# A change to a kernel

A Trainium2 kernel in raw Bass. Each change is traced through the code before it is run; then its result is given, and at the end why.

## The inputs

The reference program's inputs, by name, type and shape:

~~~text
dense_ctx: float32 [1024, 16]
ids: int32 [1024, 32]
tbl_0: float32 [12500, 32]
tbl_1: float32 [125000, 32]
tbl_2: float32 [125000, 32]
tbl_3: float32 [12500, 32]
tbl_4: float32 [1250, 32]
tbl_5: float32 [125000, 32]
tbl_6: float32 [1250, 32]
tbl_7: float32 [1000, 32]
tbl_8: float32 [1000, 32]
tbl_9: float32 [12500, 32]
tbl_10: float32 [1000, 32]
tbl_11: float32 [1000, 32]
tbl_12: float32 [12500, 32]
tbl_13: float32 [1250, 32]
tbl_14: float32 [1000, 32]
tbl_15: float32 [1250, 32]
tbl_16: float32 [1000, 32]
tbl_17: float32 [125000, 32]
tbl_18: float32 [1250, 32]
tbl_19: float32 [1250, 32]
tbl_20: float32 [125000, 32]
tbl_21: float32 [1000, 32]
tbl_22: float32 [125000, 32]
tbl_23: float32 [1250, 32]
tbl_24: float32 [1000, 32]
tbl_25: float32 [12500, 32]
tbl_26: float32 [1000, 32]
tbl_27: float32 [1250, 32]
tbl_28: float32 [1250, 32]
tbl_29: float32 [1250, 32]
tbl_30: float32 [1250, 32]
tbl_31: float32 [125000, 32]
W_top1: float32 [272, 512]
b_top1: float32 [512]
W_top2: float32 [512, 256]
b_top2: float32 [256]
W_top3: float32 [256, 1]
L0_rec_W0: float32 [1024, 128]
L0_rec_W1: float32 [4096, 128]
~~~

## The kernel

This version passes the check below. Parts that the changes do not touch are left out, as marked.

~~~python
import concourse.bass as bass
from concourse import mybir
from contextlib import ExitStack
import itertools
F32 = mybir.dt.float32
I32 = mybir.dt.int32
ALU = mybir.AluOpType
ACT = mybir.ActivationFunctionType
P = 128
N_FIELDS = 32
DIM = 32
NQ = 4
HALF = 16
SUB = 8
PAIRS = 28
THIRD = 32
MORE = 16
RTC = 2 * P + MORE
RAB = HALF * HALF
ONES = 16
SLOTS = 59
Y1T = 7
# ... lines 23 to 41 stand in the diff
    B = out.shape[0]
    ND, H1, H2 = dense_t.shape[0], w_top1.shape[2], w_top2.shape[2]
    TILES = B // P
    UNITS = 4
    UG = 8
    GROUPS = 8
    TRIOS = 3
    SLOTS_TILE = UNITS * TRIOS
# ... lines 50 to 55 stand in the diff
    KT = 56
    ctx = ExitStack()
    with ctx:
        def sb(name, shape, dt=F32):
            return ctx.enter_context(nc.sbuf_tensor(name, shape, dt))
        def ps(name, shape):
            return ctx.enter_context(nc.psum_tensor(name, shape, F32))
        def sem(name):
            return ctx.enter_context(nc.semaphore(name))
        def view(t, at, dims):
            return bass.AP(t.tensor, t.offset + at, [list(t.ap[0])] + [list(d) for d in dims])
        ident = sb("ident", [P, P])
        idc = sb("idc", [P, TILES, P // NQ], I32)
        base = sb("base", [P, 1], I32)
        rows = sb("rows", [P, TILES, P // NQ], I32)
        sym = sb("sym", [P, RTC + RAB])
        y1w = sb("y1w", [P, Y1T, P])
        wt1 = sb("wt1", [P, 2, H1])
        wt1d = sb("wt1d", [P, H1])
        wt2 = sb("wt2", [P, N1, H2])
        dT = sb("dT", [P, B])
        vec = sb("vec", [P, N1 + 2 * N2])
# ... lines 78 to 90 stand in the diff
        h2 = sb("h2", [P, N2, P])
        y = [sb(f"y{i}", [1, P]) for i in range(2)]
        w1s = TS[1][:, 0:F, :]
# ... lines 94 to 101 stand in the diff
        M = ps("M", [P, N1, P])
        const_s = sem("const_s")
        table_loaded = sem("table_loaded")
        ids_loaded = sem("ids_loaded")
        w0_loaded = sem("w0_loaded")
        y1_loaded = sem("y1_loaded")
        w1_loaded = [sem(f"w1_loaded{i}") for i in range(W1P)]
        tower_loaded = sem("tower_loaded")
        rows_made = sem("rows_made")
        zeroed = sem("zeroed")
        ones_set = sem("ones_set")
        tower_zero = sem("tower_zero")
        sym_made = sem("sym_made")
        y1w_made = sem("y1w_made")
        wt3_made = sem("wt3_made")
        gathered = [[sem(f"gathered{i}{j}") for j in range(UNITS)] for i in range(2)]
        rt_made = sem("rt_made")
# ... lines 119 to 137 stand in the diff
        y1_kept = sem("y1_kept")
        l1_made = sem("l1_made")
        l1_kept = sem("l1_kept")
        l1_also = sem("l1_also")
        l2_made = sem("l2_made")
        l2_kept = sem("l2_kept")
        l2_also = sem("l2_also")
        y_made = sem("y_made")
        y_kept = sem("y_kept")
        y_stored = [sem(f"y_stored{i}") for i in range(2)]
        def wait(eng, s, value):
# ... lines 149 to 171 stand in the diff
            if k > 0 and j < KT // Y2_PER:
                return k - 1, range(Y2_PER * j, Y2_PER * j + Y2_PER)
            return None
        def tile_at(t, step):
            k, j = divmod(t, SLOTS_TILE)
# ... lines 177 to 182 stand in the diff
            eng.dma_start(idc[:, :, :], ids).then_inc(ids_loaded, 16)
            eng.dma_start(base[:, :], bases).then_inc(ids_loaded, 16)
            eng.dma_start(sym[:, :], w0_cols[0]).then_inc(w0_loaded, 16)
            eng.dma_start(raw, w0_cols[1]).then_inc(w0_loaded, 16)
            per = F // W1P
            for i in range(W1P):
                eng.dma_start(w1s[:, per * i:per * i + per, :], w1[:, per * i:per * i + per, :]).then_inc(w1_loaded[i], 16)
            eng.dma_start(y1w[:, :, :], w0_rows[0]).then_inc(y1_loaded, 16)
            eng.dma_start(raw_y1, w0_rows[1]).then_inc(y1_loaded, 16)
            eng.dma_start(wt1[:, :, :], w_top1).then_inc(tower_loaded, 16)
            eng.dma_start(wt2[:, :, :], w_top2).then_inc(tower_loaded, 16)
            eng.dma_start(vec[:, :], vec_in).then_inc(tower_loaded, 16)
            eng.wait_ge(tower_zero, 3)
            eng.dma_start(wt1d[0:ND, :], w_dense).then_inc(tower_loaded, 16)
            eng.dma_start(dT[0:ND, :], dense_t).then_inc(tower_loaded, 16)
            for k in range(TILES):
                eng.wait_ge(y_kept, k + 1)
                eng.dma_start(out[P * k:P * k + P, :].rearrange("b o -> o b"), y[k % 2][:, :]).then_inc(y_stored[k % 2], 16)
            for par in range(2):
                eng.wait_ge(y_stored[par], 16 * (TILES // 2))
        @block.gpsimd
        def _(eng):
            eng.memset(ident[:, :], 0.0).then_inc(const_s, 1)
            eng.wait_ge(const_s, 1)
            eng.affine_select(out=ident[:, :], in_=ident[:, :], compare_op=ALU.not_equal, fill=1.0,
                              base=0, pattern=[[-1, P]], channel_multiplier=1).then_inc(const_s, 1)
            eng.wait_ge(rows_made, 1)
            for k in range(TILES):
                par = k % 2
                for unit in range(UNITS):
                    wait(eng, et_made, UNITS * (k - 2) + unit + 1)
                    for g in range(UG * unit, UG * unit + UG):
                        eng.indirect_dma_start(emb[par][:, g, :], None, table,
                                               bass.IndirectOffsetOnAxis(rows[:, k, g:g + 1], 0))\
                           .then_inc(gathered[par][unit], 16)
        @block.scalar
        def _(eng):
            def copy(dst, src):
# ... lines 221 to 256 stand in the diff
                copy(C[:, 4 * q:4 * q + 4, :].rearrange("p a l -> p (a l)"), bank).then_inc(c_kept, 1)
            def y2_copy(k):
                eng.wait_ge(y2_made, k + 1)
                wait(eng, l1_made, k)
                copy(zf[:, 1, :], WA[:, 0:P]).then_inc(y2_kept, 1)
            def y1_copy(k):
                eng.wait_ge(y1_made, k + 1)
                wait(eng, l1_made, k)
                copy(zf[:, 0, :], M[:, 0, :]).then_inc(y1_kept, 1)
            def hidden1(k):
                eng.wait_ge(l1_made, k + 1)
                wait(eng, l2_made, k)
                for a in range(N1):
                    eng.activation(h1[:, a, :], M[:, a, :], ACT.Relu, bias=vec[:, a:a + 1]).then_inc(l1_kept, 1)
            def hidden2(k):
                eng.wait_ge(l2_made, k + 1)
                wait(eng, y_made, k)
                for a in range(N2):
                    eng.activation(h2[:, a, :], M[:, a, :], ACT.Relu, bias=vec[:, N1 + a:N1 + a + 1]).then_inc(l2_kept, 1)
            def y_copy(k):
                eng.wait_ge(y_made, k + 1)
                wait(eng, y_stored[k % 2], 16 * (k // 2))
                copy(y[k % 2][:, :], M[0:1, 0, :]).then_inc(y_kept, 1)
            eng.wait_ge(const_s, 2)
# ... lines 281 to 301 stand in the diff
                pieces = y2_range(t)
                if pieces is not None and pieces[1][-1] == KT - 1:
                    y2_copy(pieces[0])
                if tile_at(t, Y1_AT) is not None:
                    y1_copy(tile_at(t, Y1_AT))
                if tile_at(t, L1_AT) is not None:
                    hidden1(tile_at(t, L1_AT))
                if tile_at(t, L2_AT) is not None:
# ... lines 310 to 315 stand in the diff
                eng.wait_ge(l1_made, END + c + 1)
                eng.activation(h1[:, c, :], L1_BANKS[c], ACT.Relu, bias=vec[:, c:c + 1]).then_inc(l1_kept, 1)
            eng.wait_ge(l2_made, END + 1)
            eng.activation(h2[:, 0, :], L2_BANKS[0], ACT.Relu, bias=vec[:, N1:N1 + 1]).then_inc(l2_kept, 1)
            y_copy(END)
        @block.vector
        def _(eng):
            def add(dst, a, b, s):
                eng.tensor_tensor(dst, a, b, ALU.add).then_inc(s, 1)
            def rt(h, col, dims):
# ... lines 326 to 429 stand in the diff
                                      ALU.mult).then_inc(z_made, 1)
                    eng.tensor_copy(view(rest, MORE, [[THIRD, GROUPS], [1, HALF]]), field(0, [[F, GROUPS], [1, HALF]]))\
                       .then_inc(z_made, 1)
            def rest_copies(u, part):
                k, unit = divmod(u, UNITS)
                ts = TS[k % 2]
                eng.wait_ge(t3_made, u + 1)
# ... lines 437 to 450 stand in the diff
            every = view(base[:, :], 0, [[0, TILES * P // NQ]])
            eng.tensor_tensor(rows[:, :, :].rearrange("p k g -> p (k g)"), idc[:, :, :].rearrange("p k g -> p (k g)"),
                              every, ALU.add).then_inc(rows_made, 1)
            for part in (wt1d[:, :], dT[:, :], wt3[:, :, :]):
                eng.memset(part, 0.0).then_inc(tower_zero, 1)
            for part in (eblk[0][:, :, :, :], eblk[1][:, :, :, :], TS[0][:, REST1, :], TS[1][:, REST1, :], TH[:, :, MORE:]):
                eng.memset(part, 0.0).then_inc(zeroed, 1)
            eng.wait_ge(w0_loaded, 16 * 2)
            eng.tensor_tensor(sym[:, :], sym[:, :], raw, ALU.add).then_inc(sym_made, 1)
# ... lines 460 to 478 stand in the diff
            eng.wait_ge(l2_made, END)
            for c in range(1, N1, 2):
                eng.wait_ge(l1_made, END + c + 1)
                eng.tensor_scalar(h1[:, c, :], L1_BANKS[c], vec[:, c:c + 1], 0.0, ALU.add, ALU.max).then_inc(l1_also, 1)
            eng.wait_ge(y_made, END)
            eng.wait_ge(l2_made, END + 2)
            eng.tensor_scalar(h2[:, 1, :], L2_BANKS[1], vec[:, N1 + 1:N1 + 2], 0.0, ALU.add, ALU.max).then_inc(l2_also, 1)
        @block.tensor
        def _(eng):
            def w0_w1(h):
# ... lines 489 to 514 stand in the diff
                k, unit = divmod(u, UNITS)
                eng.wait_ge(gathered[k % 2][unit], 16 * UG * (k // 2 + 1))
                wait(eng, z_made, NZ * u)
                for q in range(2):
                    g = UG * unit + NQ * q
                    t = eng.transpose(ET[:, P * q:P * q + P], emb[k % 2][:, g:g + NQ, :].rearrange("p g d -> p (g d)"), ident[:, :])
                t.then_inc(et_made, 1)
            def triples(t):
                u, r = divmod(t, TRIOS)
                if r == 0:
                    eng.wait_ge(z_made, NZ * (u + 1))
# ... lines 526 to 554 stand in the diff
                    m.then_inc(y2_made, 1)
# ... lines 556 to 564 stand in the diff
                m.then_inc(y1_made, 1)
            def hidden1(k):
                eng.wait_ge(y1_kept, k + 1)
                eng.wait_ge(y2_kept, k + 1)
                eng.wait_ge(tower_loaded, 16 * 5)
                for a in range(N1):
                    cols = slice(P * a, P * a + P)
                    for c in range(2):
                        eng.matmul(M[:, a, :], wt1[:, c, cols], zf[:, c, :], start=(c == 0), stop=False)
                    m = eng.matmul(M[:, a, :], wt1d[:, cols], dT[:, P * k:P * k + P], start=False, stop=True)
                m.then_inc(l1_made, 1)
            def hidden2(k):
                eng.wait_ge(l1_kept, N1 * (k + 1))
                for a in range(N2):
                    cols = slice(P * a, P * a + P)
                    for c in range(N1):
                        m = eng.matmul(M[:, a, :], wt2[:, c, cols], h1[:, c, :], start=(c == 0), stop=(c == N1 - 1))
                m.then_inc(l2_made, 1)
            def result(k):
                eng.wait_ge(l2_kept, N2 * (k + 1))
                eng.wait_ge(wt3_made, 1)
                for a in range(N2):
                    m = eng.matmul(M[:, 0, :], wt3[:, a, :], h2[:, a, :], start=(a == 0), stop=(a == N2 - 1))
                m.then_inc(y_made, 1)
            def last_tile():
                second(END, range(KT - 14))
                first(END)
                second(END, range(KT - 14, KT))
                eng.wait_ge(y1_kept, TILES)
                for a in range(N1):
                    eng.matmul(L1_BANKS[a], wt1[:, 0, P * a:P * a + P], zf[:, 0, :], start=True, stop=False)
                for a in range(N1):
                    eng.matmul(L1_BANKS[a], wt1d[:, P * a:P * a + P], dT[:, P * END:P * END + P], start=False, stop=False)
                eng.wait_ge(y2_kept, TILES)
                for a in range(N1):
                    eng.matmul(L1_BANKS[a], wt1[:, 1, P * a:P * a + P], zf[:, 1, :], start=False, stop=True).then_inc(l1_made, 1)
                for c in range(N1):
                    if c % 2 == 0:
                        eng.wait_ge(l1_kept, N1 * END + c // 2 + 1)
                    else:
                        eng.wait_ge(l1_also, c // 2 + 1)
                    for a in range(N2):
                        m = eng.matmul(L2_BANKS[a], wt2[:, c, P * a:P * a + P], h1[:, c, :], start=(c == 0), stop=(c == N1 - 1))
                        if c == N1 - 1:
                            m.then_inc(l2_made, 1)
                eng.wait_ge(l2_kept, N2 * END + 1)
                eng.matmul(M[:, 0, :], wt3[:, 0, :], h2[:, 0, :], start=True, stop=False)
                eng.wait_ge(l2_also, 1)
                eng.matmul(M[:, 0, :], wt3[:, 1, :], h2[:, 1, :], start=False, stop=True).then_inc(y_made, 1)
            eng.wait_ge(const_s, 2)
# ... lines 615 to 628 stand in the diff
                        weights(2 * (t - C_AT) + q)
                if y2_range(t) is not None:
                    second(*y2_range(t))
                if tile_at(t, Y1_AT) is not None:
                    first(tile_at(t, Y1_AT))
                if tile_at(t, L1_AT) is not None:
                    hidden1(tile_at(t, L1_AT))
                if tile_at(t, L2_AT) is not None:
                    hidden2(tile_at(t, L2_AT))
                if tile_at(t, Y_AT) is not None:
                    result(tile_at(t, Y_AT))
            last_tile()
def kernel(**inputs):
    import numpy as np
    import concourse.bacc as bacc
    from concourse.bass_utils import run_bass_kernel_spmd
    F = N_FIELDS
    ids = np.asarray(inputs["ids"])
    batch = ids.shape[0]
    w0 = np.asarray(inputs["L0_rec_W0"])
    n_out = w0.shape[1]
    across = [(a, HALF + b) for a in range(HALF) for b in range(HALF)]
    pairs = pair_columns() + across
    cols = np.zeros((2, len(pairs), n_out), w0.dtype)
    for n, (a, b) in enumerate(pairs):
        cols[0, n] = w0[F * a + b]
        if a != b:
            cols[1, n] = w0[F * b + a]
    where = {pair: n for n, pair in enumerate(pairs)}
    by_row = np.zeros((2, P, Y1T, n_out), w0.dtype)
    by_row[:, :, 0], by_row[:, :, 1] = cols[:, 0:P], cols[:, P:2 * P]
    by_row[:, 0:MORE, 2] = cols[:, 2 * P:2 * P + MORE]
    for c in range(HALF):
        for a in range(HALF):
            by_row[:, 32 * (c % 4) + MORE + a, 3 + c // 4] = cols[:, where[a, HALF + c]]
    tiles = ids.reshape(batch // P, 4, 2, 4, 4, F).transpose(3, 5, 0, 1, 2, 4).reshape(P, batch // P, P // NQ)
    tables = [np.asarray(inputs[f"tbl_{f}"]) for f in range(F)]
    starts = [0] + list(itertools.accumulate(len(t) for t in tables))[:F - 1]
    bases = np.tile(np.array(starts, ids.dtype), NQ).reshape(P, 1)
    vec = np.concatenate([np.asarray(inputs[n]).reshape(-1, P) for n in ("b_top1", "b_top2", "W_top3")]).T
    w_top1, w_top2, w1 = (np.asarray(inputs[n]) for n in ("W_top1", "W_top2", "L0_rec_W1"))
    by_partition = [w[:len(w) // P * P].reshape(-1, P, w.shape[1]).transpose(1, 0, 2) for w in (w_top1, w_top2, w1)]
    laid = {"dense_t": np.asarray(inputs["dense_ctx"]).T, "ids": tiles, "W_top1": by_partition[0], "vec": vec,
            "W_dense": w_top1[len(w_top1) // P * P:], "W_top2": by_partition[1], "W0_cols": cols.transpose(0, 2, 1),
# ... lines 673 to 684 left out
~~~

## The check

Each version is built for the chip and then run in the instruction-level simulator with its race detector on. The run must end, and the outputs must be finite and agree with the reference within bounds. A version can fail by a data race, a semaphore race, a deadlock, NaN or inf, wrong values, a read of memory that it has not written, or a refusal by the build. The simulator fills memory that was never written with NaN and refuses most reads of bytes that still belong to an earlier tile.

## Change 1, to the kernel above

~~~diff
--- before.py
+++ after.py
@@ -23,19 +23,19 @@
 def off(s):
     return sum(SUB - r for r in range(1, s))
 def pair_columns():
-    cols = [None] * (2 * P + MORE)
+    cols = [None] * RTC
+    for p in range(4):
+        f0 = SUB * p
+        for s in range(1, SUB):
+            for i in range(SUB - s):
+                cols[32 * p + off(s) + i] = (f0 + i, f0 + i + s)
+        for i in range(4):
+            cols[32 * p + PAIRS + i] = (f0 + i, f0 + i)
+            cols[2 * P + 4 * p + i] = (f0 + 4 + i, f0 + 4 + i)
     for X in range(2):
-        for e in range(2):
-            f0 = HALF * X + SUB * e
-            for s in range(1, SUB):
-                for i in range(SUB - s):
-                    cols[P * X + 32 * e + off(s) + i] = (f0 + i, f0 + i + s)
-            for i in range(4):
-                cols[P * X + 32 * e + PAIRS + i] = (f0 + i, f0 + i)
-                cols[2 * P + 4 * (2 * X + e) + i] = (f0 + 4 + i, f0 + 4 + i)
         for i in range(SUB):
             for k in range(SUB):
-                cols[P * X + 64 + SUB * i + k] = (HALF * X + i, HALF * X + SUB + k)
+                cols[P + 64 * X + SUB * i + k] = (HALF * X + i, HALF * X + SUB + k)
     return cols
 def dlrm_cin_tower(nc, dense_t, ids, bases, table, w_top1, w_dense, vec_in, w_top2, w0_cols, w0_rows, w1, out):
     F, D, L = N_FIELDS, DIM, P
@@ -50,6 +50,8 @@
     TOTAL = TILES * SLOTS_TILE
     ALL = TILES * UNITS
     C33 = F + 1
+    C17 = HALF + 1
+    EB = NQ * 2 * C17
     N1, N2 = H1 // P, H2 // P
     NZ = 11
     W1P = 8
@@ -78,13 +80,14 @@
         wt3 = sb("wt3", [P, N2, P])
         emb = [sb(f"emb{i}", [P, P // NQ, D]) for i in range(2)]
         eT = sb("eT", [P, GROUPS * F])
-        eblk = [sb(f"eblk{i}", [P, GROUPS, NQ, C33]) for i in range(2)]
-        zT = [sb(f"zT{i}", [P, GROUPS, 2 * P]) for i in range(2)]
+        eblk = [sb(f"eblk{i}", [P, GROUPS, NQ, 2 * C17]) for i in range(2)]
+        zP = [sb(f"zP{i}", [P, GROUPS, P]) for i in range(2)]
+        zQ = [sb(f"zQ{i}", [P, GROUPS, 2, 64]) for i in range(2)]
         z3 = [sb(f"z3{i}", [P, GROUPS, THIRD]) for i in range(2)]
         TS = [sb(f"TS{i}", [P, SLOTS, P]) for i in range(2)]
         RT = sb("RT", [P, F, RTC])
         RX = sb("RX", [P, F, RAB])
-        OWN = sb("OWN", [P, 2, SUB, 2, 64])
+        QC = sb("QC", [P, HALF, P])
         TH = sb("TH", [P, F, THIRD])
         zf = sb("zf", [P, 2, P])
         h1 = sb("h1", [P, N1, P])
@@ -94,8 +97,8 @@
         raw = TS[0][:, 0:5, :].rearrange("p a b -> p (a b)")[:, 0:RTC + RAB]
         raw_y1 = TS[0][:, 5:5 + Y1T, :]
         C = RX[:, :, :].rearrange("p h (x l) -> p (h x) l", l=L)
-        TA = [ps(f"TA{i}", [P, 512]) for i in range(2)]
-        TB = [ps(f"TB{i}", [P, 512]) for i in range(2)]
+        PA = [ps(f"PA{i}", [P, 512]) for i in range(2)]
+        QB = [ps(f"QB{i}", [P, 512]) for i in range(2)]
         T3 = ps("T3", [P, 512])
         ET = ps("ET", [P, 512])
         WA = ps("WA", [P, 512])
@@ -119,19 +122,23 @@
         rx_made = sem("rx_made")
         rt_kept = sem("rt_kept")
         rx_kept = sem("rx_kept")
-        first_added = sem("first_added")
-        second_added = sem("second_added")
+        own_first = [sem(f"own_first{i}") for i in range(2)]
+        own_added = [sem(f"own_added{i}") for i in range(2)]
+        early_first = sem("early_first")
+        late_first = sem("late_first")
+        added = sem("added")
         c_made = sem("c_made")
         c_kept = sem("c_kept")
         et_made = sem("et_made")
         eblk_made = sem("eblk_made")
         z_made = sem("z_made")
-        ta_made = sem("ta_made")
-        ta_kept = sem("ta_kept")
-        tb_made = sem("tb_made")
-        tb_kept = sem("tb_kept")
+        p_made = sem("p_made")
+        p_kept = sem("p_kept")
+        q_made = sem("q_made")
+        q_kept = sem("q_kept")
         t3_made = sem("t3_made")
         t3_kept = sem("t3_kept")
+        t3_also = sem("t3_also")
         y2_made = sem("y2_made")
         y2_kept = sem("y2_kept")
         y1_made = sem("y1_made")
@@ -149,23 +156,19 @@
             if value > 0:
                 eng.wait_ge(s, value)
         END = TILES - 1
-        FIRST_ADDS, SECOND_ADDS = 36, 32
         CB = KT // 4
         def trio(r):
             return range(3 * r, min(3 * r + 3, GROUPS))
-        FULL, OWNS, REST, REST1 = (0, 25), (17, 42), 50, 58
+        ACROSS, REST, REST1 = C33, 50, 58
         def slot_of(kt):
-            X, n = divmod(kt, 24)
-            if X == 2:
-                return REST + n
-            if n >= 16:
-                return OWNS[X] + n - 16
-            return FULL[X] + (1 + n if X == 0 else n)
-        Y1_SLOTS = (FULL[0], FULL[1] + HALF, REST1, REST + 4, REST + 5, REST + 6, REST + 7)
+            if kt < F:
+                return kt + (kt >= HALF)
+            return ACROSS + 1 + kt - F if kt < F + HALF else REST + kt - F - HALF
+        Y1_SLOTS = (ONES, ACROSS, REST1, REST + 4, REST + 5, REST + 6, REST + 7)
         Y2_PER = 7
         C_AT = SLOTS_TILE - CB // 2
         Y1_AT, L1_AT, L2_AT, Y_AT = 8, 9, 10, 11
-        L1_BANKS = (TA[0][:, 0:P], TA[1][:, 0:P], TB[0][:, 0:P], TB[1][:, 0:P])
+        L1_BANKS = (PA[0][:, 0:P], PA[1][:, 0:P], QB[0][:, 0:P], QB[1][:, 0:P])
         L2_BANKS = (T3[:, 0:P], ET[:, 0:P])
         def y2_range(t):
             k, j = divmod(t, SLOTS_TILE)
@@ -177,6 +180,7 @@
             if k >= 1 and j == step:
                 return k - 1
             return None
+        EARLY_AT = (8, 18)
         block = ctx.enter_context(nc.Block())
         @block.sync
         def _(eng):
@@ -221,36 +225,43 @@
                 return eng.activation(dst, src, ACT.Copy)
             def rt_copy(h):
                 eng.wait_ge(rt_made, h + 1)
-                copy(RT[:, h, :], TA[h % 2][:, 0:RTC]).then_inc(rt_kept, 1)
+                copy(RT[:, h, :], PA[h % 2][:, 0:RTC]).then_inc(rt_kept, 1)
             def rx_copy(p):
                 eng.wait_ge(rx_made, p + 1)
-                copy(RX[:, 2 * p:2 * p + 2, :].rearrange("p h x -> p (h x)"), TB[p % 2][:, :]).then_inc(rx_kept, 1)
+                copy(RX[:, 2 * p:2 * p + 2, :].rearrange("p h x -> p (h x)"), QB[p % 2][:, :]).then_inc(rx_kept, 1)
             def eblk_copy(u):
                 eng.wait_ge(et_made, u + 1)
                 wait(eng, t3_made, u - 1)
                 for v in range(NQ):
                     r = slice(DIM * v, DIM * v + DIM)
-                    dst = view(eblk[u % 2][r, :, :, :], C33 * v, [[NQ * C33, GROUPS], [HALF + 1, 2], [1, HALF]])
+                    dst = view(eblk[u % 2][r, :, :, :], 2 * C17 * v + 1, [[EB, GROUPS], [C17, 2], [1, HALF]])
                     copy(dst, ET[r, 0:GROUPS * F].rearrange("p (g x h) -> p g x h", x=2, h=HALF)).then_inc(eblk_made, 1)
                 copy(eT[:, :], ET[:, 0:GROUPS * F]).then_inc(eblk_made, 1)
-            def side_copy(X, t, made, kept):
+            def part_copy(t):
                 k, j = divmod(t, SLOTS_TILE)
                 unit, r = divmod(j, TRIOS)
                 n = NQ * len(trio(r))
                 b0 = 32 * unit + NQ * trio(r)[0]
-                bank = (TA, TB)[X][t % 2]
-                ts = TS[k % 2]
-                eng.wait_ge(made, t + 1)
+                eng.wait_ge(p_made, t + 1)
                 if j == 0:
                     wait(eng, y2_made, k - 1)
                     wait(eng, y1_made, k - 1)
-                full = HALF if X == 0 else 0
-                copy(view(ts[:, :, :], P * FULL[X] + b0, [[P, HALF + 1], [1, n]]),
-                     view(bank[:, :], full, [[1, HALF + 1], [C33, n]])).then_inc(kept, 1)
-                for e in range(2):
-                    at = (HALF + 1 if X else 0) + SUB * e
-                    copy(view(ts[64 * e:64 * e + 64, :, :], P * OWNS[X] + b0, [[P, SUB], [1, n]]),
-                         view(bank[0:64, :], at, [[1, SUB], [C33, n]])).then_inc(kept, 1)
+                copy(view(TS[k % 2][:, :, :], b0, [[P, C33], [1, n]]), view(PA[t % 2][:, :], 0, [[1, C33], [C33, n]])).then_inc(p_kept, 1)
+            def across_copy(u):
+                k, unit = divmod(u, UNITS)
+                eng.wait_ge(q_made, u + 1)
+                for x in range(2):
+                    copy(view(TS[k % 2][:, :, :], P * ACROSS + 32 * unit + HALF * x, [[P, C17], [1, HALF]]),
+                         view(QB[x][:, :], 0, [[1, C17], [C17, HALF]])).then_inc(q_kept, 1)
+            def rest_copies(u, j):
+                k, unit = divmod(u, UNITS)
+                b0 = 32 * unit + 8 * j
+                src = T3[32 * j:32 * j + 32, :]
+                eng.wait_ge(t3_made, u + 1)
+                for q in range(NQ):
+                    copy(view(TS[k % 2][32 * q:32 * q + 32, :, :], P * REST + b0, [[4 * P, 2], [P, 4], [1, 8]]),
+                         view(src, q, [[C17, 2], [4, 4], [C33, 8]])).then_inc(t3_also, 1)
+                copy(TS[k % 2][0:32, REST1, b0:b0 + 8], view(src, ONES, [[C33, 8]])).then_inc(t3_also, 1)
             def c_copy(q):
                 eng.wait_ge(c_made, q + 1)
                 bank = WA[:, :] if q % 2 else M[:, :, :].rearrange("p a b -> p (a b)")
@@ -281,21 +292,24 @@
             copy(h2[:, 0, 0:1], ident[:, 0:1]).then_inc(table_loaded, 1)
             eng.wait_ge(table_loaded, 1)
             eng.wait_ge(zeroed, 5)
-            eng.wait_ge(ones_set, 2 * NQ)
+            eng.wait_ge(ones_set, 4 * NQ)
             for h in range(F):
                 rt_copy(h)
                 if h % 2 == 1:
                     rx_copy(h // 2)
-                if h == 24:
-                    eblk_copy(0)
+                if h in EARLY_AT:
+                    eblk_copy(EARLY_AT.index(h))
             eng.wait_ge(tower_loaded, 16 * 5)
             copy(wt3[:, :, 0], vec[:, N1 + N2:]).then_inc(wt3_made, 1)
             for t in range(TOTAL):
                 u, r = divmod(t, TRIOS)
-                if r == 0 and u + 1 < ALL:
+                if r == 0 and len(EARLY_AT) <= u + 1 < ALL:
                     eblk_copy(u + 1)
-                side_copy(0, t, ta_made, ta_kept)
-                side_copy(1, t, tb_made, tb_kept)
+                part_copy(t)
+                if r == 0 and u > 0:
+                    across_copy(u - 1)
+                if r > 0 and u > 0:
+                    rest_copies(u - 1, r + 1)
                 if C_AT <= t < C_AT + CB // 2:
                     for q in range(2):
                         c_copy(2 * (t - C_AT) + q)
@@ -310,6 +324,9 @@
                     hidden2(tile_at(t, L2_AT))
                 if tile_at(t, Y_AT) is not None:
                     y_copy(tile_at(t, Y_AT))
+            across_copy(ALL - 1)
+            for j in range(2, NQ):
+                rest_copies(ALL - 1, j)
             y1_copy(END)
             y2_copy(END)
             for c in range(0, N1, 2):
@@ -326,104 +343,108 @@
                 return view(RT[:, :, :], RTC * h + col, dims)
             def rx(h, col, dims):
                 return view(RX[:, :, :], RAB * h + col, dims)
-            def own(slot, half, col, dims):
-                return view(OWN[:, :, :, :, :], P * slot + 64 * half + col, dims)
             def th(c, x, dims):
                 return view(TH[:, :, :], THIRD * c + x, dims)
-            XS = HALF * RTC + P
-            XO = SUB * P
-            def across(X):
-                return (HALF, 1) if X == 0 else (1, HALF)
-            def full_adds(X, second, part):
-                Y = 1 - X
-                f, c = across(X)
-                if part == 0:
-                    dst = rt(HALF * Y, P * X + 64, [[RTC, HALF], [SUB, SUB], [1, SUB]])
-                    src = rx(HALF * X + SUB, 0, [[c, HALF], [f, SUB], [RAB, SUB]]) if second else \
-                        rx(HALF * X, SUB * f, [[c, HALF], [RAB, SUB], [f, SUB]])
-                    add(dst, dst, src, second_added if second else first_added)
-                    return
+            def apart_across(X, e, c0, cn, second, s_done):
                 for s in range(1, SUB) if second else range(0, SUB):
                     n = SUB - s if s else 4
-                    col = off(s) if s else PAIRS
-                    dst = rt(HALF * Y, P * X + col, [[RTC, HALF], [32, 2], [1, n]])
+                    dst = rt(HALF * (1 - X) + c0, 32 * (2 * X + e) + (off(s) if s else PAIRS), [[RTC, cn], [1, n]])
                     h, other = (s, 0) if second else (0, s)
-                    src = rx(HALF * X + h, f * other, [[c, HALF], [SUB * RAB + SUB * f, 2], [RAB + f, n]])
-                    add(dst, dst, src, second_added if second else first_added)
-            def own_adds(e, second):
+                    add(dst, dst, rx(HALF * X + SUB * e + h, HALF * c0 + SUB * e + other, [[HALF, cn], [RAB + 1, n]]), s_done)
+            def both_across(X, c0, cn, second, s_done):
+                for s in range(1, SUB) if second else range(0, SUB):
+                    n = SUB - s if s else 4
+                    dst = rt(HALF * (1 - X) + c0, 64 * X + (off(s) if s else PAIRS), [[RTC, cn], [32, 2], [1, n]])
+                    h, other = (s, 0) if second else (0, s)
+                    add(dst, dst, rx(HALF * X + h, HALF * c0 + other, [[HALF, cn], [SUB * RAB + SUB, 2], [RAB + 1, n]]), s_done)
+            def cross_first(X, c0, cn, s_done):
+                dst = rt(HALF * (1 - X) + c0, P + 64 * X, [[RTC, cn], [SUB, SUB], [1, SUB]])
+                add(dst, dst, rx(HALF * X, HALF * c0 + SUB, [[HALF, cn], [RAB, SUB], [1, SUB]]), s_done)
+            def cross_second(X, c0, cn, s_done):
+                add(view(QC[:, :, :], P * c0 + 64 * X, [[P, cn], [SUB, SUB], [1, SUB]]),
+                    rt(HALF * (1 - X) + c0, P + 64 * X, [[RTC, cn], [SUB, SUB], [1, SUB]]),
+                    rx(HALF * X + SUB, HALF * c0, [[HALF, cn], [1, SUB], [RAB, SUB]]), s_done)
+            def own_adds(X, e, second):
                 f, c = (SUB, 1) if e == 0 else (1, SUB)
                 for s in range(1, SUB) if second else range(0, SUB):
                     n = SUB - s if s else 4
-                    col = 32 * e + (off(s) if s else PAIRS)
-                    dst = own(0, 1 - e, col, [[XO, 2], [P, SUB], [1, n]])
-                    one = dst if second else rt(SUB * (1 - e), col, [[XS, 2], [RTC, SUB], [1, n]])
+                    dst = rt(HALF * X + SUB * (1 - e), 32 * (2 * X + e) + (off(s) if s else PAIRS), [[RTC, SUB], [1, n]])
                     h, other = (s, 0) if second else (0, s)
-                    two = rt(SUB * e + h, 64 + f * other, [[XS, 2], [c, SUB], [RTC + f, n]])
-                    add(dst, one, two, second_added if second else first_added)
-            def own_same(X):
-                eng.tensor_copy(own(0, 0, XO * X, [[96, 2], [P, SUB], [1, 32]]),
-                                rt(HALF * X, P * X, [[SUB * RTC + 32, 2], [RTC, SUB], [1, 32]])).then_inc(second_added, 1)
+                    add(dst, dst, rt(HALF * X + SUB * e + h, P + 64 * X + f * other, [[c, SUB], [RTC + f, n]]),
+                        (own_added if second else own_first)[X])
             def rest_across(X):
-                Y = 1 - X
-                f, c = across(X)
-                add(th(HALF * Y, SUB * X, [[THIRD, HALF], [4, 2], [1, 4]]),
-                    rt(HALF * Y, 2 * P + SUB * X, [[RTC, HALF], [4, 2], [1, 4]]),
-                    rx(HALF * X + 4, 4 * f, [[c, HALF], [SUB * RAB + SUB * f, 2], [RAB + f, 4]]), first_added)
+                add(th(HALF * (1 - X), SUB * X, [[THIRD, HALF], [4, 2], [1, 4]]),
+                    rt(HALF * (1 - X), 2 * P + SUB * X, [[RTC, HALF], [4, 2], [1, 4]]),
+                    rx(HALF * X + 4, 4, [[HALF, HALF], [SUB * RAB + SUB, 2], [RAB + 1, 4]]), added)
             def rest_own(e):
                 f, c = (SUB, 1) if e == 0 else (1, SUB)
                 add(th(SUB * (1 - e), 4 * e, [[HALF * THIRD + SUB, 2], [THIRD, SUB], [1, 4]]),
                     rt(SUB * (1 - e), 2 * P + 4 * e, [[HALF * RTC + SUB, 2], [RTC, SUB], [1, 4]]),
-                    rt(SUB * e + 4, 64 + 4 * f, [[XS, 2], [c, SUB], [RTC + f, 4]]), first_added)
+                    rt(SUB * e + 4, P + 4 * f, [[HALF * RTC + 64, 2], [c, SUB], [RTC + f, 4]]), added)
             def rest_same(X):
                 eng.tensor_copy(th(HALF * X, SUB * X, [[SUB * THIRD + 4, 2], [THIRD, SUB], [1, 4]]),
-                                rt(HALF * X, 2 * P + SUB * X, [[SUB * RTC + 4, 2], [RTC, SUB], [1, 4]])).then_inc(second_added, 1)
-            def weights(t):
-                if t == 0:
+                                rt(HALF * X, 2 * P + SUB * X, [[SUB * RTC + 4, 2], [RTC, SUB], [1, 4]])).then_inc(added, 1)
+            def own_sums(X):
+                for e in range(2):
+                    own_adds(X, e, False)
+                eng.wait_ge(own_first[X], 2 * SUB)
+                for e in range(2):
+                    own_adds(X, e, True)
+            def early_sums():
+                eng.wait_ge(rt_kept, HALF + SUB)
+                eng.wait_ge(rx_kept, (HALF + SUB) // 2)
+                both_across(0, 0, SUB, False, early_first)
+                cross_first(0, 0, SUB, early_first)
+                apart_across(1, 0, 0, HALF, False, early_first)
+                cross_first(1, 0, HALF, late_first)
+                eng.wait_ge(early_first, 2 * SUB + 1)
+                both_across(0, 0, SUB, True, added)
+                cross_second(0, 0, SUB, added)
+                apart_across(1, 0, 0, HALF, True, added)
+            def late_sums(part):
+                if part == 0:
                     eng.wait_ge(rt_kept, F)
                     eng.wait_ge(rx_kept, F // 2)
+                    both_across(0, SUB, SUB, False, late_first)
+                    cross_first(0, SUB, SUB, late_first)
+                    apart_across(1, 1, 0, HALF, False, late_first)
                     for X in range(2):
-                        for part in range(2):
-                            full_adds(X, False, part)
                         rest_across(X)
-                if t == 1:
-                    for e in range(2):
-                        own_adds(e, False)
-                        rest_own(e)
-                if t == 2:
-                    eng.wait_ge(first_added, FIRST_ADDS + 2)
-                    for X in range(2):
-                        for part in range(2):
-                            full_adds(X, True, part)
+                        rest_own(X)
                         rest_same(X)
-                        own_same(X)
-                if t == 3:
-                    for e in range(2):
-                        own_adds(e, True)
+                if part == 1:
+                    own_sums(1)
+                if part == 2:
+                    eng.wait_ge(late_first, 2 * SUB + 2)
+                    both_across(0, SUB, SUB, True, added)
+                    cross_second(0, SUB, SUB, added)
+                    apart_across(1, 1, 0, HALF, True, added)
+                    cross_second(1, 0, HALF, added)
             def field(a, dims):
                 return view(ET[:, :], a, dims)
             def copied(a, dims):
                 return view(eT[:, :], a, dims)
             def products(u, part):
-                both = 2 * GROUPS
-                pairs, rest = zT[u % 2][:, :, :], z3[u % 2][:, :, :]
+                parts, sides = 4 * GROUPS, 2 * GROUPS
+                within, across, rest = zP[u % 2][:, :, :], zQ[u % 2][:, :, :, :], z3[u % 2][:, :, :]
                 def apart(s):
-                    some = [[HALF, both], [SUB, 2], [1, SUB - s]]
-                    eng.tensor_tensor(view(pairs, off(s), [[P, both], [32, 2], [1, SUB - s]]), field(0, some), copied(s, some),
+                    some = [[SUB, parts], [1, SUB - s]]
+                    eng.tensor_tensor(view(within, off(s), [[32, parts], [1, SUB - s]]), field(0, some), copied(s, some),
                                       ALU.mult).then_inc(z_made, 1)
                 if part == 0:
                     eng.wait_ge(eblk_made, (NQ + 1) * (u + 1))
                     wait(eng, t3_made, u - 1)
-                    eng.tensor_tensor(view(pairs, 64, [[P, both], [SUB, SUB], [1, SUB]]),
-                                      field(0, [[HALF, both], [1, SUB], [0, SUB]]),
-                                      copied(SUB, [[HALF, both], [0, SUB], [1, SUB]]), ALU.mult).then_inc(z_made, 1)
+                    eng.tensor_tensor(view(across, 0, [[64, sides], [SUB, SUB], [1, SUB]]),
+                                      field(0, [[HALF, sides], [1, SUB], [0, SUB]]),
+                                      copied(SUB, [[HALF, sides], [0, SUB], [1, SUB]]), ALU.mult).then_inc(z_made, 1)
                 if part == 1:
                     for s in range(1, 5):
                         apart(s)
                 if part == 2:
                     for s in range(5, SUB):
                         apart(s)
-                    some = [[HALF, both], [SUB, 2], [1, 4]]
-                    eng.tensor_tensor(view(pairs, PAIRS, [[P, both], [32, 2], [1, 4]]), field(0, some), copied(0, some),
+                    some = [[SUB, parts], [1, 4]]
+                    eng.tensor_tensor(view(within, PAIRS, [[32, parts], [1, 4]]), field(0, some), copied(0, some),
                                       ALU.mult).then_inc(z_made, 1)
                     some = [[F, GROUPS], [SUB, 4], [1, 4]]
                     eng.tensor_tensor(view(rest, 0, [[THIRD, GROUPS], [4, 4], [1, 4]]), field(4, some), copied(4, some),
@@ -437,14 +458,14 @@
                 if unit == 0 and part == 0:
                     wait(eng, y2_made, k - 1)
                     wait(eng, y1_made, k - 1)
-                for j, q in itertools.product(range(NQ), range(NQ + 1)):
-                    if (5 * j + q) // 7 != part:
+                for j, q in itertools.product(range(2), range(NQ + 1)):
+                    if (5 * j + q) // 4 != part:
                         continue
                     b0 = 32 * unit + 8 * j
                     src = T3[32 * j:32 * j + 32, :]
                     if q < NQ:
                         eng.tensor_copy(view(ts[32 * q:32 * q + 32, :, :], P * REST + b0, [[4 * P, 2], [P, 4], [1, 8]]),
-                                        view(src, q, [[HALF + 1, 2], [4, 4], [C33, 8]])).then_inc(t3_kept, 1)
+                                        view(src, q, [[C17, 2], [4, 4], [C33, 8]])).then_inc(t3_kept, 1)
                     else:
                         eng.tensor_copy(ts[0:32, REST1, b0:b0 + 8], view(src, ONES, [[C33, 8]])).then_inc(t3_kept, 1)
             eng.wait_ge(ids_loaded, 16 * 2)
@@ -460,19 +481,24 @@
             eng.wait_ge(zeroed, 5)
             for i in range(2):
                 for v in range(NQ):
-                    eng.memset(eblk[i][DIM * v:DIM * v + DIM, :, v, ONES], 1.0).then_inc(ones_set, 1)
+                    for one in (0, C17):
+                        eng.memset(eblk[i][DIM * v:DIM * v + DIM, :, v, one], 1.0).then_inc(ones_set, 1)
             eng.wait_ge(y1_loaded, 16 * 2)
             eng.tensor_tensor(y1w[:, :, :], y1w[:, :, :], raw_y1, ALU.add).then_inc(y1w_made, 1)
-            for part in range(3):
-                products(0, part)
+            for u in range(len(EARLY_AT)):
+                for part in range(3):
+                    products(u, part)
+            eng.wait_ge(rt_kept, HALF)
+            own_sums(0)
+            early_sums()
             for t in range(TOTAL):
                 u, r = divmod(t, TRIOS)
-                if u + 1 < ALL:
+                if t < TRIOS:
+                    late_sums(t)
+                if len(EARLY_AT) <= u + 1 < ALL:
                     products(u + 1, r)
                 if u > 0:
                     rest_copies(u - 1, r)
-                if t < SLOTS_TILE:
-                    weights(t)
             for part in range(3):
                 rest_copies(ALL - 1, part)
             eng.wait_ge(tower_loaded, 16 * 5)
@@ -489,26 +515,31 @@
                 if h % (F // W1P) == 0:
                     eng.wait_ge(w1_loaded[h // (F // W1P)], 16)
                 wait(eng, rt_kept, h - 1)
-                eng.matmul(TA[h % 2][:, 0:RTC], w1s[:, h, :], sym[:, 0:RTC], start=True, stop=True).then_inc(rt_made, 1)
+                eng.matmul(PA[h % 2][:, 0:RTC], w1s[:, h, :], sym[:, 0:RTC], start=True, stop=True).then_inc(rt_made, 1)
                 p, x = divmod(h, 2)
                 if x == 0:
                     wait(eng, rx_kept, p - 1)
-                m = eng.matmul(TB[p % 2][:, RAB * x:RAB * x + RAB], w1s[:, h, :], sym[:, RTC:], start=True, stop=True)
+                over = view(sym[:, :], RTC, [[1, HALF], [HALF, HALF]] if h < HALF else [[HALF, HALF], [1, HALF]])
+                m = eng.matmul(QB[p % 2][:, RAB * x:RAB * x + RAB].rearrange("p (c f) -> p c f", f=HALF), w1s[:, h, :], over,
+                               start=True, stop=True)
                 if x == 1:
                     m.then_inc(rx_made, 1)
             def weights(q):
                 bank = WA[:, :] if q % 2 else M[:, :, :].rearrange("p a b -> p (a b)")
                 if q == 0:
-                    eng.wait_ge(second_added, SECOND_ADDS + 2)
+                    eng.wait_ge(added, 2 * (2 * SUB - 1) + 9)
+                    for X in range(2):
+                        eng.wait_ge(own_added[X], 2 * (SUB - 1))
                 wait(eng, c_kept, q - 1)
                 for x in range(4):
-                    X, n = divmod(4 * q + x, 24)
-                    if X == 2:
-                        piece = TH[:, 4 * n:4 * n + 4, :].rearrange("p c x -> p (c x)")
-                    elif n >= HALF:
-                        piece = OWN[:, X, n - HALF, :, :].rearrange("p e x -> p (e x)")
+                    kt = 4 * q + x
+                    if kt < F:
+                        piece = RT[:, kt, 0:P]
+                    elif kt < F + HALF:
+                        piece = QC[:, kt - F, :]
                     else:
-                        piece = RT[:, HALF * (1 - X) + n, P * X:P * X + P]
+                        n = 4 * (kt - F - HALF)
+                        piece = TH[:, n:n + 4, :].rearrange("p c x -> p (c x)")
                     m = eng.transpose(bank[:, P * x:P * x + P], piece, ident[:, :])
                 m.then_inc(c_made, 1)
             def emb_transposes(u):
@@ -526,29 +557,40 @@
                 if t == 0:
                     eng.wait_ge(rt_kept, F)
                     eng.wait_ge(rx_kept, F // 2)
-                for X, (bank, made, kept) in enumerate(((TA[t % 2], ta_made, ta_kept), (TB[t % 2], tb_made, tb_kept))):
-                    wait(eng, kept, 3 * (t - 1))
-                    for x, g in enumerate(trio(r)):
-                        at = NQ * C33 * x
-                        m = eng.matmul(bank[:, at:at + NQ * C33], zT[u % 2][:, g, P * X:P * X + P],
-                                       eblk[u % 2][:, g, :, :].rearrange("p v c -> p (v c)"), start=True, stop=True)
-                    m.then_inc(made, 1)
+                wait(eng, p_kept, t - 1)
+                for x, g in enumerate(trio(r)):
+                    m = eng.matmul(PA[t % 2][:, NQ * C33 * x:NQ * C33 * x + NQ * C33].rearrange("p (v c) -> p v c", c=C33),
+                                   zP[u % 2][:, g, :], eblk[u % 2][:, g, :, 1:], start=True, stop=True)
+                m.then_inc(p_made, 1)
+            def across_triples(u):
+                wait(eng, q_kept, 2 * u)
+                for g in range(GROUPS):
+                    at = NQ * C17 * (g % 4)
+                    for X in range(2):
+                        m = eng.matmul(QB[g // 4][64 * X:64 * X + 64, at:at + NQ * C17].rearrange("p (v c) -> p v c", c=C17),
+                                       zQ[u % 2][:, g, X, :], eblk[u % 2][:, g, :, C17 * (1 - X):C17 * (2 - X)],
+                                       start=True, stop=True)
+                m.then_inc(q_made, 1)
             def other_triples(u):
-                wait(eng, t3_kept, 20 * u)
+                wait(eng, t3_kept, 10 * u)
+                wait(eng, t3_also, 10 * u)
                 for x in range(2):
                     for j in range(NQ):
                         g = 2 * j + x
-                        m = eng.matmul(T3[32 * j:32 * j + 32, NQ * C33 * x:NQ * C33 * x + NQ * C33], z3[u % 2][:, g, :],
-                                       eblk[u % 2][:, g, :, :].rearrange("p v c -> p (v c)"), start=True, stop=True)
+                        at = NQ * C33 * x
+                        m = eng.matmul(T3[32 * j:32 * j + 32, at:at + NQ * C33].rearrange("p (v c) -> p v c", c=C33),
+                                       z3[u % 2][:, g, :], eblk[u % 2][:, g, :, 1:], start=True, stop=True)
                 m.then_inc(t3_made, 1)
             def second(k, pieces):
                 if pieces[0] == 0:
-                    eng.wait_ge(ta_kept, 3 * SLOTS_TILE * (k + 1))
-                    eng.wait_ge(tb_kept, 3 * SLOTS_TILE * (k + 1))
+                    eng.wait_ge(p_kept, SLOTS_TILE * (k + 1))
                     eng.wait_ge(c_kept, CB)
                     wait(eng, y2_kept, k)
-                if pieces[-1] >= 48:
-                    eng.wait_ge(t3_kept, 20 * UNITS * (k + 1))
+                if pieces[-1] >= F:
+                    eng.wait_ge(q_kept, 2 * UNITS * (k + 1))
+                if pieces[-1] >= F + HALF:
+                    eng.wait_ge(t3_kept, 10 * UNITS * (k + 1))
+                    eng.wait_ge(t3_also, 10 * UNITS * (k + 1))
                 for kt in pieces:
                     m = eng.matmul(WA[:, 0:P], C[:, kt, :], TS[k % 2][:, slot_of(kt), :], start=(kt == 0), stop=(kt == KT - 1))
                 if pieces[-1] == KT - 1:
@@ -556,9 +598,10 @@
             def first(k):
                 eng.wait_ge(y1w_made, 1)
                 eng.wait_ge(c_kept, CB)
-                eng.wait_ge(ta_kept, 3 * SLOTS_TILE * (k + 1))
-                eng.wait_ge(tb_kept, 3 * SLOTS_TILE * (k + 1))
-                eng.wait_ge(t3_kept, 20 * UNITS * (k + 1))
+                eng.wait_ge(p_kept, SLOTS_TILE * (k + 1))
+                eng.wait_ge(q_kept, 2 * UNITS * (k + 1))
+                eng.wait_ge(t3_kept, 10 * UNITS * (k + 1))
+                eng.wait_ge(t3_also, 10 * UNITS * (k + 1))
                 wait(eng, y_kept, k)
                 for x, slot in enumerate(Y1_SLOTS):
                     m = eng.matmul(M[:, 0, :], y1w[:, x, :], TS[k % 2][:, slot, :], start=(x == 0), stop=(x == Y1T - 1))
@@ -615,14 +658,15 @@
             eng.wait_ge(sym_made, 1)
             for h in range(F):
                 w0_w1(h)
-                if h == 24:
-                    emb_transposes(0)
+                if h in EARLY_AT:
+                    emb_transposes(EARLY_AT.index(h))
             for t in range(TOTAL):
                 u, r = divmod(t, TRIOS)
-                if r == 0 and u + 1 < ALL:
+                if r == 0 and len(EARLY_AT) <= u + 1 < ALL:
                     emb_transposes(u + 1)
                 triples(t)
                 if r == TRIOS - 1:
+                    across_triples(u)
                     other_triples(u)
                 if C_AT <= t < C_AT + CB // 2:
                     for q in range(2):
~~~

### Trace

1. Hunks in diff order.
   - `pair_columns`: RT columns become four within-part blocks of 32, two cross blocks at `P + 64*X`, then the rest at `2*P`.
   - Constants `C17` = 17 and `EB` = 136.
   - SBUF: `eblk` 34 wide, `zT` split into `zP`/`zQ`, `OWN` replaced by `QC`.
   - PSUM `TA`/`TB` renamed `PA`/`QB`.
   - Semaphores: `own_first`, `own_added`, `early_first`, `late_first`, `added`, `p_*`, `q_*`, `t3_also`.
   - Slot map, `Y1_SLOTS`, `L1_BANKS`, `EARLY_AT`.
   - Scalar: `part_copy`, `across_copy`, half of `rest_copies`.
   - Vector: new weight adds, products and start-up order.
   - Tensor: `over` view, `weights`, `triples`, `across_triples`, `other_triples`, waits in `second` and `first`.

2. Columns: block p holds 28 pairs plus 4 squares, so 4 × 32 = 128. Cross blocks fill 128..255 and the rest 256..271, so all 272 = `RTC` columns are filled.

3. Space: `eblk` grows by 2·8·4·1·4 = 256 bytes per partition. `zP` + `zQ` = 8192 + 8192 equals the old `zT` at 16384. `QC` = 16·128·4 = 8192 equals the old `OWN`. Growth is 256 bytes in all. Eight PSUM banks stay eight, since `PA` and `QB` are renames.

4. `eblk` layout: ones at columns 0 and 17, fields at 1..16 and 18..33 through `2*C17*v + 1` with step `C17`. `eblk[...][:, g, :, 1:]` gives 33 columns with the one at index 16 = `ONES`. The across slice is 17:34 for X=0 and 0:17 for X=1, each with its one first, which suits slot `ACROSS`. Ones: 2·4·2 = 16 increments against `eng.wait_ge(ones_set, 4 * NQ)` = 16.

5. Could the early second unit overwrite ET or eT while unit 0 still reads them? `emb_transposes(1)` at h = 18 carries `wait(eng, z_made, NZ * u)` = 11, and `products(0)` makes 1 + 4 + 3 + 1 + 2 = 11. The copy into eT waits `et_made` 2, after that transpose. So ET and eT are free by then.

6. T3 evacuation: vector takes j = 0, 1, with (5j+q)//4 running 0..9 over parts 0, 1, 2, hence 10 increments. Scalar takes j = 2 at r = 1 and j = 3 at r = 2, 5 each, hence 10 on `t3_also`. `other_triples` waits 10u on both. Is the same bank read by two engines a collision? Vector reads partitions 0..63 and scalar 64..127; the Trainium skill's PSUM page lets different quadrants of one bank be accessed together, so these reads do not meet.

7. QB: `across_triples(u)` writes 4·68 = 272 columns per bank, M = 64 at partitions 0 and 64. It waits `q_kept` 2u, and `across_copy` makes 2 per unit. At u = 0 the earlier RX copies out of QB are covered by `eng.wait_ge(rx_kept, F // 2)` in `triples(0)`. PA alternates with `wait(eng, p_kept, t - 1)`, one increment per `part_copy`. The totals 12(k+1) and 8(k+1) in `second` match.

8. Early adds: are RT and RX rows read before they exist? `own_sums(0)` waits `rt_kept` 16 and touches rows 0..15 only. `early_sums` waits `rt_kept` 24 and `rx_kept` 12, covering rows 0..23. `both_across(0, 0, SUB, ...)` writes RT rows 16..23 and reads RX rows 0..15; `apart_across(1, 0, ...)` reads RX rows 16..23. Every row is present.

9. Read-after-write on vector. `own_first[X]`: 2 × 8 = 16 against `2 * SUB` = 16. `early_first`: 8 + 1 + 8 = 17 against `2 * SUB + 1` = 17. `late_first`: 1 from `cross_first(1, 0, HALF, late_first)`, then 8 + 1 + 8, gives 18 against `2 * SUB + 2` = 18. The second passes start only after the first passes have finished. Own reads (rows of half X, columns P+64X) are disjoint from cross writes (rows of the other half, same columns).

10. Hand-over to the tensor engine: `eng.wait_ge(added, 2 * (2 * SUB - 1) + 9)`. With `SUB` = 8 this asks for 2·15 + 9 = 39. Who increments `added`?
    - `early_sums`: `both_across(0, 0, SUB, True, added)` runs s = 1..7, 7; `cross_second(0, 0, SUB, added)`, 1; `apart_across(1, 0, 0, HALF, True, added)`, 7. Subtotal 15.
    - `late_sums(0)`: for X in 0, 1, `rest_across`, `rest_own` and `rest_same`, one each. Subtotal 6, running total 21.
    - `late_sums(1)`: `own_sums(1)` uses only `own_first[1]` and `own_added[1]`. Subtotal 0.
    - `late_sums(2)`: both 7, `cross_second` 1, apart 7, `cross_second(1, 0, HALF, added)` 1. Subtotal 16, running total 37.

11. Is 37 really the most? `add` is `eng.tensor_tensor(dst, a, b, ALU.add).then_inc(s, 1)`, one increment per call. `early_sums()` is called once. `late_sums(t)` runs under `if t < TRIOS`, so t = 0, 1, 2, once each. The first passes use `own_first`, `early_first` or `late_first`. `added` is a name that this diff introduces, so unchanged lines cannot raise it. Against 37, a constant of `+ 7` would be met; `+ 9` leaves the wait two short. As a cross-check, the old counts came out exactly: `SECOND_ADDS + 2` = 34 was 16 full, 2 `rest_same`, 2 `own_same`, 14 own. The neighbouring wait is sound: `own_added[X]` gets 2·7 = 14 against `2 * (SUB - 1)` = 14.

12. Is the wait reached? `CB` = 14 and `C_AT` = 12 − 7 = 5, so at t = 5 the tensor queue calls `weights(0)`, where `if q == 0` is true. Before that, nothing appears to block: `triples(0..5)` need products of units 0 and 1, already early, and vector reaches `late_sums` as RT and RX are kept. At t = 5 tensor has issued `across_triples(1)` and `other_triples(1)`, then stops with `added` at 37 at most.

13. Consequence: scalar calls `c_copy(0)` at t = 5 and waits `c_made` 1, which never comes. Vector runs on until it needs an `eblk_made` or `t3_made` that only the stalled engines lead to. Sync waits on `y_kept`. All four wait for ever.

14. Remaining places: `slot_of` maps 0..31 to slots 0..15 and 17..32, 32..47 to 34..49, 48..55 to 50..57, in step with `weights` taking RT, `QC` and TH pieces. `over` swaps c and f for h < 16 by `[[1, HALF], [HALF, HALF]]`, which agrees with the adds indexing `HALF * c + f`. No second fault shows.

15. Weighing: accesses before t = 5 are ordered by the counts in steps 5 to 9. The wait for 39 against 37 increments holds on every schedule, so it is the fault that will be met first. The forecast is that the tensor engine will stop in `weights(0)` and the run will deadlock.

Verdict before the run: it deadlocks (chance of passing: 4 in 100).

### Result

The version deadlocked.

~~~text
DeadlockException: Deadlock detected!
simulate(): machine quiescent with 7 timeline(s) still parked — deadlock:
  Core 0: PE is stuck at I-3304 (EventSemaphore, just before kernel.py:543): added (Sem139) is 37 and must be >= 39. Everything found on this core that adds to it has run; DVE I-2268 (TensorTensor, kernel.py:341) is the last in program order.
  Core 0: ACT is stuck at I-1042 (Activation, kernel.py:225): c_made (Sem140) is 0 and must be >= 1. PE I-3308 (Matmult, kernel.py:543) would add 1, but comes 4 instructions after I-3304, where PE is stuck; 13 more instructions would add to it.
  Core 0: SP is stuck at I-73 (DMACopy, kernel.py:204): y_kept (Sem163) is 0 and must be >= 1. ACT I-1250 (Activation, kernel.py:225) would add 1, but comes 148 instructions after I-1042, where ACT is stuck; 7 more instructions would add to it.
  Core 0: PL is stuck at I-367 (RegisterMove, just before kernel.py:219): et_made (Sem142) is 3 and must be >= 4. PE I-3316 (Matmult, kernel.py:551) would add 1, but comes 11 instructions after I-3304, where PE is stuck; 28 more instructions would add to it.
  Core 0: DVE is stuck at I-2296 (EventSemaphore, just before kernel.py:437): eblk_made (Sem143) is 15 and must be >= 20. ACT I-1047 (Activation, kernel.py:225) would add 1, but comes 3 instructions after I-1042, where ACT is stuck; 144 more instructions would add to it.
~~~

## Trying a fix

Step 10 found this fault: PE stands at I-3304 with `added` at 37 against 39, the bound in `weights(0)`. All 37 adders belong there, none is missing. The repair must ask for exactly 37, which is `2 * (2 * SUB - 1) + 7`; no other new count is off.

~~~diff
--- before.py
+++ after.py
@@ -528,5 +528,5 @@
                 bank = WA[:, :] if q % 2 else M[:, :, :].rearrange("p a b -> p (a b)")
                 if q == 0:
-                    eng.wait_ge(added, 2 * (2 * SUB - 1) + 9)
+                    eng.wait_ge(added, 2 * (2 * SUB - 1) + 7)
                     for X in range(2):
                         eng.wait_ge(own_added[X], 2 * (SUB - 1))
~~~

The bound becomes 37, the total of the 28 second-pass adds, three `cross_second` and six rest operations, so every piece that `weights` transposes is still awaited and the wait can end. No space or other count changes. The risk is a fault hidden beyond t = 5: the `c_copy` writes over RX, the across slots, the last tile's banks. The printed indices and waits there agree, so a pass is likely. Chance of passing: 93 in 100.

The patched version passed the check.

The pass confirms that 37 is attainable and that nothing behind the old stop fails the check; the patched version was not run on a chip. The patch cures the fault: the wait covers the full total of `added`, takes nothing from the change and adds no order beyond the awaited adds. The recounts of the try hold, and the printed code shows no other place to mend.

## Why change 1 failed

The rule comes from the code's own counts: a wait for at least a count can end only if the increments that can reach the semaphore add up to at least that count, and a wait meant to cover all of them has to ask for exactly their total. Before the change `SECOND_ADDS + 2` was 34 and met its total, which kept `weights(0)` both safe and reachable. A chip would hang too (not run): the Trainium skill, on debugging hangs, names unsatisfiable semaphore waits as a usual cause.

The trace in hindsight. The forecast was right, and steps 10 and 11 decided it. Step 12 placed the stop correctly in `weights(0)` at t = 5. Step 13 is incomplete in "All four wait for ever": the four it names do wait, but five engines are parked, since gpsimd also waits, on `et_made` for the transposes of a fourth unit. The other counts recompute as written, among them 17 for `early_first`, 18 for `late_first` and 14 for `own_added[X]`. The patched version changes only the threshold, so its pass supports, under the simulator, the ordering found in steps 5 to 9 and the T3 sharing of step 6.

To carry over. When a change regroups work among new semaphores, recount every `then_inc` per loop trip for each one against the constant its consumer waits for, since a threshold above the total attainable hangs on every schedule.
